# A change to a kernel

A Trainium2 kernel in Tile for eight cores. Each change is traced through the code before it is run; then its result is given, and at the end why.

## The inputs

From the reference program:

~~~python
kernel_name = 'mk_xattn_seq_d1_seqx_r2_9a43aa'
~~~

The reference program's inputs, by name, type and shape, before any split over the cores:

~~~text
x: bfloat16 [8, 512, 1024]
ctx_2048: bfloat16 [8, 512, 1024]
mask_Bx1xSxS2_ff0: bfloat16 [8, 1, 512, 512]
L0_xattn_Wq: bfloat16 [1024, 1024]
L0_xattn_bq: bfloat16 [1024]
L0_xattn_Wk: bfloat16 [1024, 256]
L0_xattn_bk: bfloat16 [256]
L0_xattn_Wv: bfloat16 [1024, 256]
L0_xattn_bv: bfloat16 [256]
L0_xattn_Wo: bfloat16 [1024, 1024]
L0_xattn_bo: bfloat16 [1024]
L0_xattn_gamma: bfloat16 [1024]
L0_xattn_beta: bfloat16 [1024]
~~~

## The kernel

This version passes the check below. Parts that the changes do not touch are left out, as marked.

~~~python
import concourse.bass as bass
import concourse.tile as tile
from concourse import mybir
from concourse.libnrt import (
    PhysicalAddress,
    get_dma_mask_from_physical,
    logical_to_physical_core_id,
)
from concourse.masks import make_identity
from contextlib import ExitStack
F32 = mybir.dt.float32
I32 = mybir.dt.int32
BF16 = mybir.dt.bfloat16
ACT = mybir.ActivationFunctionType
ALU = mybir.AluOpType
AX = mybir.AxisListType
ENG = mybir.EngineType
CORES = ("core_a", "core_b", "hbm")
def input_shard_spec():
    return {
        "x": (CORES, None, None),
        "ctx_2048": (CORES, None, None),
        "mask_Bx1xSxS2_ff0": (CORES, None, None, None),
    }
def kernel(tc, ins, outs):
# ... lines 26 to 35 left out
    SCALE = 1.0 / (32.0 ** 0.5)
    EPS = 1e-6
    outer, es = ExitStack(), ExitStack()
    P1 = outer.enter_context(tc.sbuf_pool(name="persist", bufs=1))
    with es:
        WK = es.enter_context(tc.sbuf_pool(name="work", bufs=2))
        PT = es.enter_context(tc.sbuf_pool(name="ptp", bufs=10))
        PS_S = es.enter_context(tc.psum_pool(name="ps_s", bufs=3))
        PS_M = es.enter_context(tc.psum_pool(name="ps_m", bufs=2))
        xT = P1.tile([128, 8, 512], BF16, name="xT")
        cT = P1.tile([128, 8, 512], BF16, name="cT")
        wq = P1.tile([128, 8, 1024], BF16, name="wq")
        wk = P1.tile([128, 8, 256], BF16, name="wk")
        wv = P1.tile([128, 8, 256], BF16, name="wv")
        wo = P1.tile([128, 8, 1024], BF16, name="wo")
        qT = P1.tile([128, 8, 512], BF16, name="qT")
        kT = P1.tile([128, 2, 512], BF16, name="kT")
        v1 = P1.tile([128, 4, 8, 33], BF16, name="v1")
        em = P1.tile([128, 4, 512], BF16, name="em")
        xr = P1.tile([128, 4, 1024], BF16, name="xr")
        brow = P1.tile([10, 128], BF16, name="brow")
        bqk = P1.tile([128, 10], F32, name="bqk")
        bqt, bkt = bqk[:, 0:8], bqk[:, 8:10]
        bvb = P1.tile([128, 256], BF16, name="bvb")
        bob = P1.tile([128, 1024], BF16, name="bob")
        gab = P1.tile([128, 1024], BF16, name="gab")
        beb = P1.tile([128, 1024], BF16, name="beb")
        ident = P1.tile([128, 128], BF16, name="ident")
        recip = P1.tile([128, 4, 32], F32, name="recip")
        nhalf = P1.tile([128, 1], F32, name="nhalf")
        arena = P1.tile([128, 28, 1024], BF16, name="arena")
        wqr = arena[:, 0:8, :]
        mk = arena[:, 8:10, :].rearrange("p a n -> p (a n)").rearrange("p (c l) -> p c l", c=4)
        cnt = P1.tile([128, 3], F32, name="cnt")
        csum = P1.tile([128, 1], F32, name="csum")
        good1 = P1.tile([128, 128], F32, name="good1")
        good = P1.tile([128, 129], BF16, name="good")
        mine = P1.tile([128, 1], F32, name="mine")
        every = P1.tile([16, 8, 1], F32, name="every")
        ones = P1.tile([128, 128], BF16, name="ones")
        bads = P1.tile([16, 1], F32, name="bads")
        badi = P1.tile([16, 1], I32, name="badi")
        zm = arena[:, 10:12, :].rearrange("p a n -> p (a n)").rearrange("p (c l) -> p c l", c=4)
        zero = P1.tile([128, 256], BF16, name="zero")
        nc.vector.memset(ones[:], 1.0)
        nc.vector.memset(zero[:], 0.0)
        nc.vector.memset(nhalf[:], -0.5)
        nc.vector.memset(v1[:, :, :, 32:33], 1.0)
        def wview(W, c0, c1, b0=0, b1=8):
            return W[b0 * 128:b1 * 128, c0:c1].rearrange("(b p) n -> p b n", p=128)
        nc.sync.dma_start_transpose(out=cT[:, :, 0:128], in_=ctx[0, 0:128])
# ... lines 87 to 107 left out
        nc.sync.dma_start(out=beb[:], in_=beta[:].partition_broadcast(128))
        make_identity(nc, ident[:])
        bank = ["m"]
        def misc(dt=F32, n=512):
            if bank[0] == "s":
                return PS_S.tile([128, 2 * n], dt, name="spt", tag="sp")[:, 0:n]
            return PS_M.tile([128, n], dt, name="misc", tag="misc")
        bps = []
        def bias_t():
            bps.append(misc(BF16, 1024))
            nc.tensor.transpose(bps[0][:, 0:10], brow[:], ident[0:10, 0:10])
        def bias_c():
            nc.vector.tensor_copy(out=bqk[:], in_=bps[0][:, 0:10])
        def mask_exp():
            nc.scalar.activation(em[:].rearrange("p c l -> p (c l)"), mk.rearrange("p c l -> p (c l)"), ACT.Exp)
        def perm_q(a, b2, engs):
            B = slice(b2 * 4, b2 * 4 + 4)
            src = wqr[:, B, a * 512:(a + 1) * 512].rearrange("p b (g j d) -> p b g j d", g=4, j=4)
            dst = wq[:, B, a * 512:(a + 1) * 512].rearrange("p b (j g d) -> p b g j d", g=4, j=4)
            for j in range(4):
                if engs[j] == "act":
                    nc.scalar.copy(dst[:, :, :, j, :], src[:, :, :, j, :])
                else:
                    eng = nc.vector if engs[j] == "dve" else nc.gpsimd
                    eng.tensor_copy(out=dst[:, :, :, j, :], in_=src[:, :, :, j, :])
        def evict_bias(dst, src, b, eng):
            if eng == "act":
                nc.scalar.activation(dst, src, ACT.Identity, bias=b, scale=1.0)
            else:
                nc.vector.tensor_scalar(out=dst, in0=src, scalar1=b, scalar2=None, op0=ALU.add)
        kps = {}
        def proj_k(a, c0, c1):
            kps[a, c0] = ps = misc()
            for b in range(8):
                nc.tensor.matmul(ps[:, 0:c1 - c0], wk[:, b, a * 128:(a + 1) * 128], cT[:, b, c0:c1],
                                 start=b == 0, stop=b == 7)
        def evict_k(a, c0, c1):
            nc.vector.tensor_scalar(out=kT[:, a, c0:c1], in0=kps[a, c0][:, 0:c1 - c0],
                                    scalar1=bkt[:, a:a + 1], scalar2=None, op0=ALU.add)
        qps = {}
        def proj_q(lc, a, j):
            L = slice(lc * 128, (lc + 1) * 128)
            if j == 0:
                qps[lc, a] = misc()
            for b in range(8):
                nc.tensor.matmul(qps[lc, a][:, j * 128:(j + 1) * 128],
                                 wq[:, b, a * 512 + j * 128:a * 512 + (j + 1) * 128], xT[:, b, L],
                                 start=b == 0, stop=b == 7)
        def evict_q(lc, a):
            L = slice(lc * 128, (lc + 1) * 128)
            nc.vector.tensor_tensor(out=qT[:, a * 4:a * 4 + 4, L],
                                    in0=qps[lc, a][:].rearrange("p (j l) -> p j l", j=4),
                                    in1=bqt[:, a * 4:a * 4 + 4].unsqueeze(2).to_broadcast([128, 4, 128]),
                                    op=ALU.add)
        vps = {}
        def proj_v(c):
            vps[c] = ps = misc()
            for b in range(8):
                nc.tensor.matmul(ps[:, 0:256], cT[:, b, c * 128:(c + 1) * 128], wv[:, b, :], start=b == 0, stop=b == 7)
        def evict_v(c):
            nc.vector.tensor_tensor(out=v1[:, c, :, 0:32], in0=vps[c][:, 0:256].rearrange("p (g d) -> p g d", d=32),
                                    in1=bvb[:].rearrange("p (g d) -> p g d", d=32), op=ALU.add)
        pts = {}
        sps = {}
        def burst(k):
            lc, a, c = bursts[k]
            L = slice(lc * 128, (lc + 1) * 128)
            pts[lc, a, c] = PT.tile([128, 4, 512], BF16, name="pt", tag="pt")
            for g in range(4):
                if g % 2 == 0:
                    sps[k, g // 2] = sp = PS_S.tile([128, 1024], F32, name="sp", tag="sp")
                r = slice(32 * g, 32 * g + 32)
                nc.tensor.matmul(sp[:, g % 2 * 512:g % 2 * 512 + 512], kT[r, a, c * 128:(c + 1) * 128],
                                 qT[r, a * 4:a * 4 + 4, L], start=True, stop=True)
        def expo(k, g):
            nc.scalar.activation(pts[bursts[k]][:, 2 * g:2 * g + 2, :].rearrange("p g n -> p (g n)"), sps[k, g][:],
                                 ACT.Exp, scale=SCALE)
        def mult(k, eng, g0=0, g1=4):
            lc, a, c = bursts[k]
            L = slice(lc * 128, (lc + 1) * 128)
            v = pts[lc, a, c][:, g0:g1, :].rearrange("p g (j l) -> p (g j) l", j=4)
            e = em[:, c, L].unsqueeze(1).to_broadcast([128, 4 * (g1 - g0), 128])
            eng.tensor_tensor(out=v, in0=v, in1=e, op=ALU.mult)
        os_, pvs = {}, {}
        def pv(lc, a, gp, half):
            if half == 0:
                pvs[lc, a, gp] = misc()
            ps = pvs[lc, a, gp]
            g = gp * 2 + half
            for j in range(4):
                hh = half * 4 + j
                for c in range(4):
                    nc.tensor.matmul(ps[:, hh * 33:hh * 33 + 33],
                                     pts[lc, a, c][:, g, j * 128:(j + 1) * 128], v1[:, c, a * 4 + g, :],
                                     start=c == 0, stop=c == 3)
        def pv_last(gp, c0, c1):
            if c0 == 0:
                pvs[3, 1, gp] = misc()
            for hh in range(8):
                g, j = gp * 2 + hh // 4, hh % 4
                for c in range(c0, c1):
                    nc.tensor.matmul(pvs[3, 1, gp][:, hh * 33:hh * 33 + 33],
                                     pts[3, 1, c][:, g, j * 128:(j + 1) * 128], v1[:, c, 4 + g, :],
                                     start=c == 0 and hh == 0, stop=c == 3 and hh == 7)
        def otr_last(gp):
            tps[3, 1, gp] = tp = misc(BF16, 1024)
            for b in range(2):
                nc.tensor.transpose(tp[:, b * 128:(b + 1) * 128],
                                    os_[3][:, 512 + (gp * 2 + b) * 128:512 + (gp * 2 + b + 1) * 128], ident[:])
        def evict_t_last(gp):
            if 3 not in oTs:
                oTs[3] = WK.tile([128, 8, 128], BF16, name="oT", tag="oT")
            nc.vector.tensor_copy(out=oTs[3][:, 4 + gp * 2:6 + gp * 2, :].rearrange("p b l -> p (b l)"),
                                  in_=tps[3, 1, gp][:, 0:256])
        def resid_last(n):
            ops[3, n] = misc()
            nc.tensor.matmul(ops[3, n][:], ident[:], xr[:, 3, n * 512:(n + 1) * 512], start=True, stop=False)
        def stat_last(n):
            if 3 not in sts:
                sts[3] = WK.tile([128, 2, 6], F32, name="st", tag="st")
            nc.vector.bn_stats(out=sts[3][:, n, :], in_=ops[3, n][:])
        def center_last(n):
            N = slice(n * 512, (n + 1) * 512)
            if n == 0:
                yos[3] = WK.tile([128, 1024], BF16, name="yo", tag="yo", bufs=4)
                ys[3] = WK.tile([128, 1024], BF16, name="y", tag="y")
            nc.vector.scalar_tensor_tensor(out=ys[3][:, N], in0=ops[3, n][:], scalar=mvs[3][:, 0:1], in1=gab[:, N],
                                           op0=ALU.subtract, op1=ALU.mult)
        def affine_last(n):
            N = slice(n * 512, (n + 1) * 512)
            nc.vector.scalar_tensor_tensor(out=yos[3][:, N], in0=ys[3][:, N], scalar=rss[3][:], in1=beb[:, N],
                                           op0=ALU.mult, op1=ALU.add)
        def filler():
            nc.tensor.matmul(misc()[:, 0:256], zero[:, 0:128], zero[:], start=True, stop=True)
        def evict_o(lc, a, gp):
            if lc not in os_:
                os_[lc] = WK.tile([128, 1024], BF16, name="o", tag="o")
            h0 = a * 16 + gp * 8
            pvv = pvs[lc, a, gp][:, 0:264].rearrange("p (h e) -> p h e", e=33)
            nc.vector.reciprocal(recip[:, lc, h0:h0 + 8], pvv[:, :, 32])
            nc.vector.tensor_tensor(out=os_[lc][:, h0 * 32:(h0 + 8) * 32].rearrange("p (h d) -> p h d", d=32),
                                    in0=pvv[:, :, 0:32],
                                    in1=recip[:, lc, h0:h0 + 8].unsqueeze(2).to_broadcast([128, 8, 32]),
                                    op=ALU.mult)
        oTs, ys, sts, tps = {}, {}, {}, {}
        def otr(lc, a):
            tps[lc, a] = tp = misc(BF16, 1024)
            for b in range(4):
                nc.tensor.transpose(tp[:, b * 128:(b + 1) * 128],
                                    os_[lc][:, a * 512 + b * 128:a * 512 + (b + 1) * 128], ident[:])
        def evict_t(lc, a):
            if lc not in oTs:
                oTs[lc] = WK.tile([128, 8, 128], BF16, name="oT", tag="oT")
            nc.vector.tensor_copy(out=oTs[lc][:, a * 4:a * 4 + 4, :].rearrange("p b l -> p (b l)"),
                                  in_=tps[lc, a][:, 0:512])
        ops = {}
        def oproj(lc, n, b0):
            N = slice(n * 512, (n + 1) * 512)
            if b0 == 0 and lc < 3:
                ops[lc, n] = misc()
            for b in range(b0, b0 + 2):
                nc.tensor.matmul(ops[lc, n][:], oTs[lc][:, b, :], wo[:, b, N], start=b == 0 and lc < 3, stop=b == 7)
        def resid(lc, n):
            N = slice(n * 512, (n + 1) * 512)
            if lc not in ys:
                ys[lc] = WK.tile([128, 1024], BF16, name="y", tag="y")
                sts[lc] = WK.tile([128, 2, 6], F32, name="st", tag="st")
            nc.vector.tensor_tensor(out=ys[lc][:, N], in0=ops[lc, n][:], in1=xr[:, lc, N], op=ALU.add)
        def stat(lc, n):
            nc.vector.bn_stats(out=sts[lc][:, n, :], in_=ys[lc][:, n * 512:(n + 1) * 512])
        mvs, ves, rss, yos = {}, {}, {}, {}
        def aggr(lc):
            mvs[lc] = WK.tile([128, 2], F32, name="mv", tag="mv")
            ves[lc] = WK.tile([128, 1], F32, name="ve", tag="ve")
            nc.vector.bn_aggr(out=mvs[lc][:], in_=sts[lc][:].rearrange("p a b -> p (a b)"))
            nc.vector.tensor_scalar(out=ves[lc][:], in0=mvs[lc][:, 1:2], scalar1=EPS, scalar2=None, op0=ALU.add)
        def rstd(lc):
            rss[lc] = WK.tile([128, 1], F32, name="rs", tag="rs")
            nc.gpsimd.tensor_tensor(out=rss[lc][:], in0=ves[lc][:], in1=nhalf[:], op=ALU.pow)
        def norm(lc):
            yos[lc] = WK.tile([128, 1024], BF16, name="yo", tag="yo", bufs=4)
            nc.vector.tensor_scalar(out=yos[lc][:], in0=ys[lc][:], scalar1=mvs[lc][:, 0:1], scalar2=rss[lc][:],
                                    op0=ALU.subtract, op1=ALU.mult)
        def scale_g(lc, eng):
            eng.tensor_tensor(out=yos[lc][:], in0=yos[lc][:], in1=gab[:], op=ALU.mult)
        def shift_b(lc, eng):
            eng.tensor_tensor(out=yos[lc][:], in0=yos[lc][:], in1=beb[:], op=ALU.add)
        def guard_m(i):
            op0, lim = [(ALU.is_gt, -200.0), (ALU.is_lt, -80.0), (ALU.is_gt, 16.0)][i]
            nc.vector.tensor_scalar(out=zm, in0=mk, scalar1=lim, scalar2=0.0, op0=op0, op1=ALU.add,
                                    accum_out=cnt[:, i:i + 1])
        def guard_mc():
            nc.vector.tensor_reduce(out=csum[:], in_=cnt[:], op=ALU.add, axis=AX.X)
            nc.vector.tensor_scalar(out=good[:, 128:129], in0=csum[:], scalar1=2048.0, scalar2=None, op0=ALU.is_equal)
        def guard_r(h0, h1):
            r = recip[:].rearrange("p c h -> p (c h)")[:, h0:h1]
            nc.vector.tensor_scalar(out=good1[:, h0:h1], in0=r, scalar1=2.0 ** -60, scalar2=None, op0=ALU.is_ge)
            nc.vector.scalar_tensor_tensor(out=good[:, h0:h1], in0=r, scalar=2.0 ** 60, in1=good1[:, h0:h1],
                                           op0=ALU.is_le, op1=ALU.mult)
        gps = []
        def guard_mm():
            gps.append(misc())
            nc.tensor.matmul(gps[0][:, 0:129], ones[:], good[:], start=True, stop=True)
        def guard_sum():
            nc.vector.tensor_reduce(out=mine[:], in_=gps[0][:, 0:129], op=ALU.add, axis=AX.X)
        def guard_send():
            cc = coll["cc"]
            cc.remote_dma_broadcast_einops(every[:], mine[0:16, :], remote_sem=cc.sems[5], repeat="R p f -> S p R f")
        def guard_all():
            coll["cc"].wait_inc(coll["cc"].sems[5], 16, acquire=[every[:]])
            nc.gpsimd.tensor_tensor(out=bads[:], in0=every[:, 0, :], in1=every[:, 1, :], op=ALU.add)
            for r in range(2, 8):
                nc.gpsimd.tensor_tensor(out=bads[:], in0=bads[:], in1=every[:, r, :], op=ALU.add)
            nc.gpsimd.tensor_scalar(out=badi[:], in0=bads[:], scalar1=-1.0, scalar2=8.0 * 128 * 129, op0=ALU.mult,
                                    op1=ALU.add)
        coll = {}
        def send(lc):
            yo = yos[lc]
            cc = coll["cc"]
            R = slice(lc * 128, (lc + 1) * 128)
            parts = [(lc, 0, 1024)] if lc < 3 else [(3, 0, 512), (4, 512, 1024)]
            for arm in tc.SwitchCoreId([ENG.Pool, ENG.SP], n=256):
                rank = arm.logical % 8
                root = logical_to_physical_core_id(arm.logical - rank, arm.node_id_4, trn_type="TRN2")
                if rank != 0:
                    pa = PhysicalAddress.from_phys(root, node_id=arm.node_id_4)
                    slot = (rank - 1) * 4 + lc
                    mask_bits = get_dma_mask_from_physical(arm.pa.phys, root)
                    for s, c0, c1 in parts:
                        cc.remote_dma(
                            arena[:, slot, c0:c1], yo[:, c0:c1], remote_sem=cc.sems[s], pid=pa.pnc,
                            routing_id=pa.rid, dma_engine_mask=mask_bits, local_sem=cc.sems[6])
                    if lc == 3:
                        cc.wait_inc(cc.sems[6], 5 * bin(mask_bits).count("1"), block_collective=True,
                                    acquire_for_writing=[yos[c][:] for c in range(4)])
                else:
                    inc = 0
                    for r in range(1, 8):
                        src = logical_to_physical_core_id(arm.logical + r, arm.node_id_4, trn_type="TRN2")
                        inc += bin(get_dma_mask_from_physical(src, root)).count("1")
                    if lc == 0:
                        cc.wait_entry_barrier(synchronizes=[arena[:]])
                    for s, c0, c1 in parts:
                        nc.sync.dma_start(out=out[0, R, c0:c1], in_=yo[:, c0:c1])
                    for s, c0, c1 in parts:
                        av = arena[:].rearrange("p (r c) n -> p r c n", c=4)[:, :, lc, c0:c1]
                        cc.wait_inc(cc.sems[s], inc, acquire=[av])
                        nc.sync.dma_start(out=out[1:8, R, c0:c1].rearrange("r p f -> p r f"), in_=av)
        units = [(0, 0), (1, 0), (0, 1), (1, 1), (2, 0), (2, 1), (3, 0), (3, 1)]
        bursts = [(lc, a, c) for lc, a in units for c in range(4)]
        pos = {u: i for i, u in enumerate(units)}
        LAST = 31
        todo = {}
        POOLX = {0, 8, 12, 16, 20, 24, 28}
        POOLN = {0}
        PRIO = {}
        def op(key, eng, dur, deps, prio, f, *args, take=None, give=None):
            todo[key] = dict(key=key, eng=eng, dur=dur, deps=deps, prio=prio + PRIO.get(key, 0.0), f=f, args=args, take=take, give=give)
        arrive = {"cT0": 3.5, "wk": 4.9, "cT1": 5.9, "br": 6.0, "cT2": 7.7, "wv": 9.3, "bvb": 9.5, "wq0": 11.1,
                  "wq1": 12.7, "x0": 13.6, "x1": 14.5, "mk": 16.4, "wqB": 19.6, "x2": 21.4, "xr": 24.6, "bo": 25.4,
                  "wo": 31.8, "gam": 32.6, "be": 33.4}
        for a in range(2):
# ... lines 370 to 384 left out
        for u, (lc, a) in enumerate(units):
# ... lines 386 to 391 left out
            for c in range(4):
                k = 4 * u + c
                op(("s", k), "pe", 0.47, [("qe", lc, a), ("ke", a, min(c, 2))] + ([("s", k - 1)] if k else []),
                   0, burst, k, take="s")
                for g in range(2):
                    op(("e", k, g), "act", 0.902,
                       [("s", k)] + ([("e", k, g - 1)] if g else []) +
                       ([("w", k - 10)] if k >= 10 and g == 0 else []), k, expo, k, g, give="s")
                if k == 31:
                    for gp in range(2):
                        op(("x", k, gp), "dve", 0.6, [("e", k, gp), "mc"], -0.4, mult, k, nc.vector,
                           2 * gp, 2 * gp + 2)
                        op(("pv", lc, a, gp, 0), "pe", 0.6, [("x", 28 + cc) for cc in range(3)], 31 + gp / 2.0,
                           pv_last, gp, 0, 3, take="m")
                        op(("pv", lc, a, gp, 1), "pe", 0.19, [("x", k, gp), ("pv", lc, a, gp, 0)], -3,
                           pv_last, gp, 3, 4)
                        op(("oe", lc, a, gp), "dve", 0.58, [("pv", lc, a, gp, 1)], -2, evict_o, lc, a, gp, give=1)
                        op(("t", lc, a, gp), "pe", 0.13, [("oe", lc, a, gp)], -3, otr_last, gp, take="m")
                        op(("te", lc, a, gp), "dve", 0.2, [("t", lc, a, gp)], -3, evict_t_last, gp, give=1)
                    continue
                xe, xd, xv = ("pool", 4.0, nc.gpsimd) if k in POOLX else ("dve", 1.13, nc.vector)
                op(("x", k), xe, xd, [("e", k, 1), "mc"], 1 + k / 1000.0, mult, k, xv)
            for gp in range(0 if last else 2):
                for h in range(2):
                    op(("pv", lc, a, gp, h), "pe", 0.39,
                       [("x", 4 * u + c) for c in range(4)] + [("ve", c) for c in range(4)] +
                       ([("pv", lc, a, gp, 0)] if h else []), 4 * u + 5 + gp / 2.0,
                       pv, lc, a, gp, h, take=None if h else "m")
                op(("oe", lc, a, gp), "dve", 0.58, [("pv", lc, a, gp, 1)], 0, evict_o, lc, a, gp, give=1)
# ... lines 421 to 424 left out
        for lc in range(4):
            ub = pos[lc, 1]
            op(("xa", lc), "pool", 2.07, ["xr", "bo"], 3 + lc, lambda lc: nc.gpsimd.tensor_tensor(
                out=xr[:, lc, :], in0=xr[:, lc, :], in1=bob[:], op=ALU.add), lc)
        for lc in range(3):
            ub = pos[lc, 1]
            for n in range(2):
                for b in range(0, 8, 2):
                    op(("o", lc, n, b), "pe", 0.53,
                       [("te", lc, 0), ("te", lc, 1)] +
                       ([("o", lc, n, b - 2)] if b else [("o", lc, 0, 6)] if n else []),
                       (4 * ub + 8 if lc < 2 else 30.6) + n / 10.0, oproj, lc, n, b, take=None if b else "m")
                op(("y", lc, n), "dve", 0.6, [("o", lc, n, 6), ("xa", lc)], -0.2, resid, lc, n, give=1)
                op(("st", lc, n), "dve", 0.6, [("y", lc, n)], 0.9 if lc < 2 else 1.0285, stat, lc, n)
            ln = 0.9 if lc < 2 else 1.0285
            op(("ag", lc), "dve", 0.28, [("st", lc, 0), ("st", lc, 1)], ln, aggr, lc)
            op(("rs", lc), "pool", 0.51, [("ag", lc)], 0, rstd, lc)
            op(("nm", lc), "dve", 0.45, [("rs", lc)], ln, norm, lc)
            e, ev, ed = ("pool", nc.gpsimd, 2.07) if lc in POOLN else ("dve", nc.vector, 0.6)
            op(("ga", lc), e, ed, [("nm", lc), "gam"], ln, scale_g, lc, ev)
            op(("be", lc), e, ed, [("ga", lc), "be"], ln, shift_b, lc, ev)
            op(("sd", lc), "pool", 0.3, [("be", lc)], 0, send, lc)
        for n in range(2):
            op(("r", 3, n), "pe", 0.27, [("xa", 3), ("te", 3, 0)], 32, resid_last, n, take="m")
# ... lines 449 to 452 left out
            op(("st", 3, n), "dve", 0.6, [("o", 3, n, 6)], -1, stat_last, n)
        op(("ag", 3), "dve", 0.28, [("st", 3, 0), ("st", 3, 1)], 0, aggr, 3)
        op(("rs", 3), "pool", 0.51, [("ag", 3)], 0, rstd, 3)
        for n in range(2):
            op(("nm", 3, n), "dve", 0.65, [("ag", 3), "gam"], 0.5 + n, center_last, n)
            op(("af", 3, n), "dve", 0.65, [("nm", 3, n), ("rs", 3), "be"], n, affine_last, n)
        op(("sd", 3), "pool", 0.3, [("af", 3, 0), ("af", 3, 1)], 0, send, 3)
# ... lines 460 to 467 left out
        op("gb", "pool", 0.3, [("sd", 3), "gs"], 0, guard_send)
        op("ga", "pool", 0.3, ["gb"], 0, guard_all)
        end = dict(arrive)
        LAT = {"pe": 0.2, "act": 0.15, "dve": 0.15, "pool": 0.15}
        free = {"s": 3, "m": 2}
# ... lines 473 to 479 left out
        def bank_of(key):
            n = {"q": 3, "pv": 4, "o": 3, "r": 3}.get(key[0]) if type(key) is tuple else None
            return (("o",) if key[0] == "r" else (key[0],)) + tuple(key[1:n]) if n else key
        def wdone(k):
            lc, a, c = bursts[k]
            return max((end.get(("pv", lc, a, gp, 1), 1e9) for gp in range(2)))
        def ready(o):
            for d in o["deps"]:
                if d[0] == "w":
                    if type(d) is tuple and wdone(d[1]) > t:
                        return False
                    if type(d) is tuple:
                        continue
                src = todo_eng.get(d)
                lag = LAT.get(src, 0.0) if src != o["eng"] else 0.13 if src == "dve" else 0.0
                if end.get(d, 1e9) + lag > t:
                    return False
            return True
        todo_eng = {k: o["eng"] for k, o in todo.items()}
        by_eng = {e: {k: o for k, o in todo.items() if o["eng"] == e} for e in busy}
        while todo:
# ... lines 501 to 503 left out
            for e in ("act", "pool", "dve", "pe"):
# ... lines 505 to 507 left out
                if e == "pe":
                    tailed = ("s", LAST) not in todo or ("s", 0) in todo
                    s = [o for o in cand if o["take"] == "s"]
                    if s:
                        soon = free["s"] + sum(1 for g in gives if g[1] == "s" and g[0] <= t + 0.04)
                        if soon >= 2:
# ... lines 514 to 517 left out
                    held = sum(1 for kk in end if kk[0] == "o" and kk[3] == 0 and kk[1] < 3 and ("o", kk[1], kk[2], 6) not in end)
# ... lines 519 to 536 left out
                if o["take"] == "s":
                    free["s"] -= 2
# ... lines 539 to 555 left out
    with outer:
        bad = nc.values_load(badi[0:1, 0:1], min_val=-8 * 128 * 129, max_val=8 * 128 * 129)
        with tc.If(bad != 0, preferred_fallthrough_block=False):
            inner = ExitStack()
            with inner:
                W = inner.enter_context(tc.sbuf_pool(name="slow", bufs=2))
                PA = inner.enter_context(tc.psum_pool(name="slow_a", bufs=2))
                PB = inner.enter_context(tc.psum_pool(name="slow_b", bufs=2))
                PC = inner.enter_context(tc.psum_pool(name="slow_c", bufs=2))
                full = [arena[:, 0:8, :], arena[:, 8:16, :], arena[:, 16:24, :], wq[:]]
                yo = xT[:].rearrange("p (c t) n -> p c (t n)", c=4)
                for lc in range(4):
                    L = slice(lc * 128, (lc + 1) * 128)
                    mrow = W.tile([128, 512], BF16, name="mrow", tag="mrow")
                    nc.sync.dma_start(out=mrow[:], in_=mask[0, 0, L, :])
                    ao = W.tile([128, 1024], BF16, name="ao", tag="ao")
                    for h in range(32):
                        a, g, j = h // 16, h // 4 % 4, h % 4
                        r = slice(32 * g, 32 * g + 32)
                        sp = PA.tile([128, 512], F32, name="ssp", tag="ssp")
                        nc.tensor.matmul(sp[:], qT[r, a * 4 + j, L], kT[r, a, :], start=True, stop=True)
                        t = W.tile([128, 512], F32, name="ts", tag="ts")
                        nc.vector.scalar_tensor_tensor(out=t[:], in0=sp[:], scalar=SCALE, in1=mrow[:], op0=ALU.mult,
                                                       op1=ALU.add)
                        mx = W.tile([128, 1], F32, name="mx", tag="mx")
                        nc.vector.tensor_reduce(out=mx[:], in_=t[:], op=ALU.max, axis=AX.X)
                        nc.vector.tensor_scalar(out=t[:], in0=t[:], scalar1=mx[:], scalar2=None, op0=ALU.subtract)
                        p = W.tile([128, 512], BF16, name="p", tag="p")
                        nc.scalar.activation(p[:], t[:], ACT.Exp)
                        tp = PB.tile([128, 512], BF16, name="stp", tag="stp")
                        for c in range(4):
                            nc.tensor.transpose(tp[:, c * 128:(c + 1) * 128], p[:, c * 128:(c + 1) * 128], ident[:])
                        pT = W.tile([128, 512], BF16, name="pT", tag="pT")
                        nc.vector.tensor_copy(out=pT[:], in_=tp[:])
                        pvp = PC.tile([128, 512], F32, name="spv", tag="spv")
# ... lines 591 to 593 left out
                        rc = W.tile([128, 1], F32, name="rc", tag="rc")
# ... lines 595 to 597 left out
                    aT = W.tile([128, 8, 128], BF16, name="aT", tag="aT")
                    for hf in range(2):
                        tp = PB.tile([128, 512], BF16, name="stp", tag="stp")
# ... lines 601 to 604 left out
                    y = W.tile([128, 1024], F32, name="sy", tag="sy")
                    st = W.tile([128, 2, 6], F32, name="sst", tag="sst")
                    for n in range(2):
                        N = slice(n * 512, (n + 1) * 512)
                        op_ = PA.tile([128, 512], F32, name="ssp", tag="ssp")
# ... lines 610 to 613 left out
                    mv = W.tile([128, 2], F32, name="smv", tag="smv")
                    rs = W.tile([128, 1], F32, name="srs", tag="srs")
# ... lines 616 to 622 left out
                with tc.collective(replica_groups=[list(range(8))], shared_outs=[arena[:], wq[:]], sems=4) as cc:
# ... lines 624 to 626 left out
                    for lc in range(4):
                        cc.wait_inc(cc.sems[lc], 16, acquire=[full[lc]])
                for lc in range(4):
                    nc.sync.dma_start(out=out[:, lc * 128:(lc + 1) * 128, :].rearrange("r p f -> p r f"), in_=full[lc])
~~~

## The check

Each version is built for the chip and then run in the instruction-level simulator with its race detector on. The run must end, and the outputs must be finite and agree with the reference within bounds. A version can fail by a data race, a semaphore race, a deadlock, NaN or inf, wrong values, a read of memory that it has not written, or a refusal by the build. The simulator fills memory that was never written with NaN and refuses most reads of bytes that still belong to an earlier tile. Tile gives a tile its slot at its first write; tiles of one tag take their slots in the order in which the code first writes them, while other ready work may be reordered; a deadlock over slots is found when the kernel is built.

## Change 1, to the kernel above

~~~diff
--- before.py
+++ after.py
@@ -65,7 +65,7 @@
         nhalf = P1.tile([128, 1], F32, name="nhalf")
         arena = P1.tile([128, 28, 1024], BF16, name="arena")
         wqr = arena[:, 0:8, :]
-        mk = arena[:, 8:10, :].rearrange("p a n -> p (a n)").rearrange("p (c l) -> p c l", c=4)
+        mk = wk[:].rearrange("p b n -> p (b n)").rearrange("p (c l) -> p c l", c=4)
         cnt = P1.tile([128, 3], F32, name="cnt")
         csum = P1.tile([128, 1], F32, name="csum")
         good1 = P1.tile([128, 128], F32, name="good1")
@@ -76,6 +76,7 @@
         bads = P1.tile([16, 1], F32, name="bads")
         badi = P1.tile([16, 1], I32, name="badi")
         zm = arena[:, 10:12, :].rearrange("p a n -> p (a n)").rearrange("p (c l) -> p c l", c=4)
+        ident_s = P1.tile([128, 128], BF16, name="ident_s")
         zero = P1.tile([128, 256], BF16, name="zero")
         nc.vector.memset(ones[:], 1.0)
         nc.vector.memset(zero[:], 0.0)
@@ -107,6 +108,7 @@
         nc.sync.dma_start(out=gab[:], in_=gamma[:].partition_broadcast(128))
         nc.sync.dma_start(out=beb[:], in_=beta[:].partition_broadcast(128))
         make_identity(nc, ident[:])
+        nc.vector.tensor_scalar(out=ident_s[:], in0=ident[:], scalar1=1.0 / SCALE, scalar2=None, op0=ALU.mult)
         bank = ["m"]
         def misc(dt=F32, n=512):
             if bank[0] == "s":
@@ -169,16 +171,21 @@
                                     in1=bvb[:].rearrange("p (g d) -> p g d", d=32), op=ALU.add)
         pts = {}
         sps = {}
-        def burst(k):
+        def burst(k, gp=None):
             lc, a, c = bursts[k]
             L = slice(lc * 128, (lc + 1) * 128)
-            pts[lc, a, c] = PT.tile([128, 4, 512], BF16, name="pt", tag="pt")
-            for g in range(4):
-                if g % 2 == 0:
-                    sps[k, g // 2] = sp = PS_S.tile([128, 1024], F32, name="sp", tag="sp")
+            gps_ = range(2) if gp is None else [gp]
+            if 0 in gps_:
+                pts[lc, a, c] = PT.tile([128, 4, 512], BF16, name="pt", tag="pt")
+            for h in gps_:
+                sps[k, h] = PS_S.tile([128, 1024], F32, name="sp", tag="sp")
+                for i in range(2 if gp is not None else 0):
+                    nc.tensor.matmul(sps[k, h][:, i * 512:i * 512 + 512], ident_s[:],
+                                     mk[:, c, L].unsqueeze(1).to_broadcast([128, 4, 128]), start=True, stop=False)
+            for g in [2 * h + i for h in gps_ for i in range(2)]:
                 r = slice(32 * g, 32 * g + 32)
-                nc.tensor.matmul(sp[:, g % 2 * 512:g % 2 * 512 + 512], kT[r, a, c * 128:(c + 1) * 128],
-                                 qT[r, a * 4:a * 4 + 4, L], start=True, stop=True)
+                nc.tensor.matmul(sps[k, g // 2][:, g % 2 * 512:g % 2 * 512 + 512], kT[r, a, c * 128:(c + 1) * 128],
+                                 qT[r, a * 4:a * 4 + 4, L], start=gp is None, stop=True)
         def expo(k, g):
             nc.scalar.activation(pts[bursts[k]][:, 2 * g:2 * g + 2, :].rearrange("p g n -> p (g n)"), sps[k, g][:],
                                  ACT.Exp, scale=SCALE)
@@ -217,15 +224,25 @@
         def evict_t_last(gp):
             if 3 not in oTs:
                 oTs[3] = WK.tile([128, 8, 128], BF16, name="oT", tag="oT")
-            nc.vector.tensor_copy(out=oTs[3][:, 4 + gp * 2:6 + gp * 2, :].rearrange("p b l -> p (b l)"),
-                                  in_=tps[3, 1, gp][:, 0:256])
-        def resid_last(n):
-            ops[3, n] = misc()
-            nc.tensor.matmul(ops[3, n][:], ident[:], xr[:, 3, n * 512:(n + 1) * 512], start=True, stop=False)
-        def stat_last(n):
-            if 3 not in sts:
-                sts[3] = WK.tile([128, 2, 6], F32, name="st", tag="st")
-            nc.vector.bn_stats(out=sts[3][:, n, :], in_=ops[3, n][:])
+            nc.scalar.copy(oTs[3][:, 4 + gp * 2:6 + gp * 2, :].rearrange("p b l -> p (b l)"),
+                           tps[3, 1, gp][:, 0:256])
+        def resid_pe(lc, n):
+            ops[lc, n] = misc()
+            nc.tensor.matmul(ops[lc, n][:], ident[:], xr[:, lc, n * 512:(n + 1) * 512], start=True, stop=False)
+        def stat_pe(lc, n):
+            if lc not in sts:
+                sts[lc] = WK.tile([128, 2, 6], F32, name="st", tag="st")
+            nc.vector.bn_stats(out=sts[lc][:, n, :], in_=ops[lc, n][:])
+        nbs = {}
+        def nbias(lc):
+            nbs[lc] = WK.tile([128, 1], F32, name="nb", tag="nb")
+            nc.vector.tensor_scalar(out=nbs[lc][:], in0=mvs[lc][:, 0:1], scalar1=rss[lc][:], scalar2=-1.0,
+                                    op0=ALU.mult, op1=ALU.mult)
+        def norm_act(lc, n):
+            if n == 0:
+                yos[lc] = WK.tile([128, 1024], BF16, name="yo", tag="yo", bufs=4)
+            nc.scalar.activation(yos[lc][:, n * 512:(n + 1) * 512], ops[lc, n][:], ACT.Identity, bias=nbs[lc][:],
+                                 scale=rss[lc][:])
         def center_last(n):
             N = slice(n * 512, (n + 1) * 512)
             if n == 0:
@@ -263,10 +280,10 @@
         ops = {}
         def oproj(lc, n, b0):
             N = slice(n * 512, (n + 1) * 512)
-            if b0 == 0 and lc < 3:
+            if b0 == 0 and lc < 2:
                 ops[lc, n] = misc()
             for b in range(b0, b0 + 2):
-                nc.tensor.matmul(ops[lc, n][:], oTs[lc][:, b, :], wo[:, b, N], start=b == 0 and lc < 3, stop=b == 7)
+                nc.tensor.matmul(ops[lc, n][:], oTs[lc][:, b, :], wo[:, b, N], start=b == 0 and lc < 2, stop=b == 7)
         def resid(lc, n):
             N = slice(n * 512, (n + 1) * 512)
             if lc not in ys:
@@ -278,12 +295,11 @@
         mvs, ves, rss, yos = {}, {}, {}, {}
         def aggr(lc):
             mvs[lc] = WK.tile([128, 2], F32, name="mv", tag="mv")
-            ves[lc] = WK.tile([128, 1], F32, name="ve", tag="ve")
             nc.vector.bn_aggr(out=mvs[lc][:], in_=sts[lc][:].rearrange("p a b -> p (a b)"))
-            nc.vector.tensor_scalar(out=ves[lc][:], in0=mvs[lc][:, 1:2], scalar1=EPS, scalar2=None, op0=ALU.add)
         def rstd(lc):
             rss[lc] = WK.tile([128, 1], F32, name="rs", tag="rs")
-            nc.gpsimd.tensor_tensor(out=rss[lc][:], in0=ves[lc][:], in1=nhalf[:], op=ALU.pow)
+            nc.gpsimd.tensor_scalar(out=rss[lc][:], in0=mvs[lc][:, 1:2], scalar1=EPS, scalar2=-0.5, op0=ALU.add,
+                                    op1=ALU.pow)
         def norm(lc):
             yos[lc] = WK.tile([128, 1024], BF16, name="yo", tag="yo", bufs=4)
             nc.vector.tensor_scalar(out=yos[lc][:], in0=ys[lc][:], scalar1=mvs[lc][:, 0:1], scalar2=rss[lc][:],
@@ -321,11 +337,12 @@
             nc.gpsimd.tensor_scalar(out=badi[:], in0=bads[:], scalar1=-1.0, scalar2=8.0 * 128 * 129, op0=ALU.mult,
                                     op1=ALU.add)
         coll = {}
-        def send(lc):
+        def send(lc, half=None):
             yo = yos[lc]
             cc = coll["cc"]
             R = slice(lc * 128, (lc + 1) * 128)
             parts = [(lc, 0, 1024)] if lc < 3 else [(3, 0, 512), (4, 512, 1024)]
+            now = parts if half is None else parts[half:half + 1]
             for arm in tc.SwitchCoreId([ENG.Pool, ENG.SP], n=256):
                 rank = arm.logical % 8
                 root = logical_to_physical_core_id(arm.logical - rank, arm.node_id_4, trn_type="TRN2")
@@ -333,11 +350,11 @@
                     pa = PhysicalAddress.from_phys(root, node_id=arm.node_id_4)
                     slot = (rank - 1) * 4 + lc
                     mask_bits = get_dma_mask_from_physical(arm.pa.phys, root)
-                    for s, c0, c1 in parts:
+                    for s, c0, c1 in now:
                         cc.remote_dma(
                             arena[:, slot, c0:c1], yo[:, c0:c1], remote_sem=cc.sems[s], pid=pa.pnc,
                             routing_id=pa.rid, dma_engine_mask=mask_bits, local_sem=cc.sems[6])
-                    if lc == 3:
+                    if half == 1:
                         cc.wait_inc(cc.sems[6], 5 * bin(mask_bits).count("1"), block_collective=True,
                                     acquire_for_writing=[yos[c][:] for c in range(4)])
                 else:
@@ -347,9 +364,9 @@
                         inc += bin(get_dma_mask_from_physical(src, root)).count("1")
                     if lc == 0:
                         cc.wait_entry_barrier(synchronizes=[arena[:]])
-                    for s, c0, c1 in parts:
+                    for s, c0, c1 in now:
                         nc.sync.dma_start(out=out[0, R, c0:c1], in_=yo[:, c0:c1])
-                    for s, c0, c1 in parts:
+                    for s, c0, c1 in parts if half != 0 else []:
                         av = arena[:].rearrange("p (r c) n -> p r c n", c=4)[:, :, lc, c0:c1]
                         cc.wait_inc(cc.sems[s], inc, acquire=[av])
                         nc.sync.dma_start(out=out[1:8, R, c0:c1].rearrange("r p f -> p r f"), in_=av)
@@ -360,9 +377,14 @@
         todo = {}
         POOLX = {0, 8, 12, 16, 20, 24, 28}
         POOLN = {0}
+        PEM = {4, 13, 22, 28, 30, 31}
         PRIO = {}
         def op(key, eng, dur, deps, prio, f, *args, take=None, give=None):
             todo[key] = dict(key=key, eng=eng, dur=dur, deps=deps, prio=prio + PRIO.get(key, 0.0), f=f, args=args, take=take, give=give)
+        def scores(k):
+            return [("s", k, 0), ("s", k, 1)] if k in PEM else [("s", k)]
+        def masked(k):
+            return [("e", k, 0), ("e", k, 1)] if k in PEM else [("x", k)]
         arrive = {"cT0": 3.5, "wk": 4.9, "cT1": 5.9, "br": 6.0, "cT2": 7.7, "wv": 9.3, "bvb": 9.5, "wq0": 11.1,
                   "wq1": 12.7, "x0": 13.6, "x1": 14.5, "mk": 16.4, "wqB": 19.6, "x2": 21.4, "xr": 24.6, "bo": 25.4,
                   "wo": 31.8, "gam": 32.6, "be": 33.4}
@@ -391,30 +413,38 @@
             last = u == 7
             for c in range(4):
                 k = 4 * u + c
-                op(("s", k), "pe", 0.47, [("qe", lc, a), ("ke", a, min(c, 2))] + ([("s", k - 1)] if k else []),
-                   0, burst, k, take="s")
+                prev = scores(k - 1)[-1:] if k else []
+                dep = [("qe", lc, a), ("ke", a, min(c, 2))]
+                if k in PEM:
+                    for g in range(2):
+                        op(("s", k, g), "pe", 0.95, dep + ["mk"] + (scores(k)[:1] if g else prev), 0, burst, k, g,
+                           take="s")
+                else:
+                    op(("s", k), "pe", 0.47, dep + prev, 0, burst, k, take="s")
                 for g in range(2):
                     op(("e", k, g), "act", 0.902,
-                       [("s", k)] + ([("e", k, g - 1)] if g else []) +
+                       [scores(k)[g if k in PEM else 0]] + ([("e", k, g - 1)] if g else []) +
                        ([("w", k - 10)] if k >= 10 and g == 0 else []), k, expo, k, g, give="s")
                 if k == 31:
                     for gp in range(2):
-                        op(("x", k, gp), "dve", 0.6, [("e", k, gp), "mc"], -0.4, mult, k, nc.vector,
-                           2 * gp, 2 * gp + 2)
-                        op(("pv", lc, a, gp, 0), "pe", 0.6, [("x", 28 + cc) for cc in range(3)], 31 + gp / 2.0,
+                        if k not in PEM:
+                            op(("x", k, gp), "dve", 0.6, [("e", k, gp), "mc"], -0.4, mult, k, nc.vector,
+                               2 * gp, 2 * gp + 2)
+                        op(("pv", lc, a, gp, 0), "pe", 0.6, masked(28) + masked(29) + masked(30), 31 + gp / 2.0,
                            pv_last, gp, 0, 3, take="m")
-                        op(("pv", lc, a, gp, 1), "pe", 0.19, [("x", k, gp), ("pv", lc, a, gp, 0)], -3,
-                           pv_last, gp, 3, 4)
+                        op(("pv", lc, a, gp, 1), "pe", 0.19,
+                           [("e" if k in PEM else "x", k, gp), ("pv", lc, a, gp, 0)], -3, pv_last, gp, 3, 4)
                         op(("oe", lc, a, gp), "dve", 0.58, [("pv", lc, a, gp, 1)], -2, evict_o, lc, a, gp, give=1)
                         op(("t", lc, a, gp), "pe", 0.13, [("oe", lc, a, gp)], -3, otr_last, gp, take="m")
-                        op(("te", lc, a, gp), "dve", 0.2, [("t", lc, a, gp)], -3, evict_t_last, gp, give=1)
+                        op(("te", lc, a, gp), "act", 0.27, [("t", lc, a, gp)], -3, evict_t_last, gp, give=1)
                     continue
-                xe, xd, xv = ("pool", 4.0, nc.gpsimd) if k in POOLX else ("dve", 1.13, nc.vector)
-                op(("x", k), xe, xd, [("e", k, 1), "mc"], 1 + k / 1000.0, mult, k, xv)
+                if k not in PEM:
+                    xe, xd, xv = ("pool", 4.0, nc.gpsimd) if k in POOLX else ("dve", 1.13, nc.vector)
+                    op(("x", k), xe, xd, [("e", k, 1), "mc"], 1 + k / 1000.0, mult, k, xv)
             for gp in range(0 if last else 2):
                 for h in range(2):
                     op(("pv", lc, a, gp, h), "pe", 0.39,
-                       [("x", 4 * u + c) for c in range(4)] + [("ve", c) for c in range(4)] +
+                       [d for c in range(4) for d in masked(4 * u + c)] + [("ve", c) for c in range(4)] +
                        ([("pv", lc, a, gp, 0)] if h else []), 4 * u + 5 + gp / 2.0,
                        pv, lc, a, gp, h, take=None if h else "m")
                 op(("oe", lc, a, gp), "dve", 0.58, [("pv", lc, a, gp, 1)], 0, evict_o, lc, a, gp, give=1)
@@ -426,37 +456,50 @@
             ub = pos[lc, 1]
             op(("xa", lc), "pool", 2.07, ["xr", "bo"], 3 + lc, lambda lc: nc.gpsimd.tensor_tensor(
                 out=xr[:, lc, :], in0=xr[:, lc, :], in1=bob[:], op=ALU.add), lc)
-        for lc in range(3):
+        for lc in range(2):
             ub = pos[lc, 1]
             for n in range(2):
                 for b in range(0, 8, 2):
                     op(("o", lc, n, b), "pe", 0.53,
                        [("te", lc, 0), ("te", lc, 1)] +
                        ([("o", lc, n, b - 2)] if b else [("o", lc, 0, 6)] if n else []),
-                       (4 * ub + 8 if lc < 2 else 30.6) + n / 10.0, oproj, lc, n, b, take=None if b else "m")
+                       4 * ub + 8 + n / 10.0, oproj, lc, n, b, take=None if b else "m")
                 op(("y", lc, n), "dve", 0.6, [("o", lc, n, 6), ("xa", lc)], -0.2, resid, lc, n, give=1)
-                op(("st", lc, n), "dve", 0.6, [("y", lc, n)], 0.9 if lc < 2 else 1.0285, stat, lc, n)
-            ln = 0.9 if lc < 2 else 1.0285
-            op(("ag", lc), "dve", 0.28, [("st", lc, 0), ("st", lc, 1)], ln, aggr, lc)
+                op(("st", lc, n), "dve", 0.6, [("y", lc, n)], 0.9, stat, lc, n)
+            op(("ag", lc), "dve", 0.08, [("st", lc, 0), ("st", lc, 1)], 0.9, aggr, lc)
             op(("rs", lc), "pool", 0.51, [("ag", lc)], 0, rstd, lc)
-            op(("nm", lc), "dve", 0.45, [("rs", lc)], ln, norm, lc)
+            op(("nm", lc), "dve", 0.45, [("rs", lc)], 0.9, norm, lc)
+        for n in range(2):
+            op(("r", 2, n), "pe", 0.27, [("xa", 2), ("te", 2, 0)] + ([("o", 2, 0, 6)] if n else []), 30.6 + n / 10.0,
+               resid_pe, 2, n, take="m")
+            for b in range(0, 8, 2):
+                op(("o", 2, n, b), "pe", 0.53, [("te", 2, 0), ("te", 2, 1), ("o", 2, n, b - 2) if b else ("r", 2, n)],
+                   30.6 + n / 10.0, oproj, 2, n, b)
+            op(("st", 2, n), "dve", 0.6, [("o", 2, n, 6)], 0.9, stat_pe, 2, n)
+            op(("nm", 2, n), "act", 0.48, [("nb", 2), ("o", 2, n, 6)] + ([("nm", 2, 0)] if n else []), 40 + n,
+               norm_act, 2, n, give=1)
+        op(("ag", 2), "dve", 0.08, [("st", 2, 0), ("st", 2, 1)], 0.9, aggr, 2)
+        op(("rs", 2), "pool", 0.51, [("ag", 2)], 0, rstd, 2)
+        op(("nb", 2), "dve", 0.07, [("rs", 2)], 0.5, nbias, 2)
+        for lc in range(3):
+            nm = [("nm", lc)] if lc < 2 else [("nm", 2, 0), ("nm", 2, 1)]
             e, ev, ed = ("pool", nc.gpsimd, 2.07) if lc in POOLN else ("dve", nc.vector, 0.6)
-            op(("ga", lc), e, ed, [("nm", lc), "gam"], ln, scale_g, lc, ev)
-            op(("be", lc), e, ed, [("ga", lc), "be"], ln, shift_b, lc, ev)
+            op(("ga", lc), e, ed, nm + ["gam"], 0.9, scale_g, lc, ev)
+            op(("be", lc), e, ed, [("ga", lc), "be"], 0.9, shift_b, lc, ev)
             op(("sd", lc), "pool", 0.3, [("be", lc)], 0, send, lc)
         for n in range(2):
-            op(("r", 3, n), "pe", 0.27, [("xa", 3), ("te", 3, 0)], 32, resid_last, n, take="m")
+            op(("r", 3, n), "pe", 0.27, [("xa", 3), ("te", 3, 0)], 32, resid_pe, 3, n, take="m")
             for b in range(0, 8, 2):
                 dep = [("o", 3, n, b - 2)] if b else [("r", 3, n)]
                 op(("o", 3, n, b), "pe", 0.53, dep + [("te", 3, 0) if b < 4 else ("te", 3, 1, b // 2 - 2)],
                    32 if b < 4 else -2, oproj, 3, n, b)
-            op(("st", 3, n), "dve", 0.6, [("o", 3, n, 6)], -1, stat_last, n)
-        op(("ag", 3), "dve", 0.28, [("st", 3, 0), ("st", 3, 1)], 0, aggr, 3)
+            op(("st", 3, n), "dve", 0.6, [("o", 3, n, 6)], -1, stat_pe, 3, n)
+        op(("ag", 3), "dve", 0.08, [("st", 3, 0), ("st", 3, 1)], 0, aggr, 3)
         op(("rs", 3), "pool", 0.51, [("ag", 3)], 0, rstd, 3)
         for n in range(2):
-            op(("nm", 3, n), "dve", 0.65, [("ag", 3), "gam"], 0.5 + n, center_last, n)
-            op(("af", 3, n), "dve", 0.65, [("nm", 3, n), ("rs", 3), "be"], n, affine_last, n)
-        op(("sd", 3), "pool", 0.3, [("af", 3, 0), ("af", 3, 1)], 0, send, 3)
+            op(("nm", 3, n), "dve", 0.66, [("ag", 3), "gam"], 0.5 + n, center_last, n)
+            op(("af", 3, n), "dve", 0.66, [("nm", 3, n), ("rs", 3), "be"], n, affine_last, n)
+            op(("sd", 3, n), "pool", 0.3, [("af", 3, n)] + ([("sd", 3, 0)] if n else []), 0, send, 3, n)
         for i in range(3):
             op(("g", i), "dve", 1.14, ["mk"], 1.3, guard_m, i)
         op("g4", "dve", 0.2, [("g", i) for i in range(3)], 1.3, guard_mc)
@@ -465,7 +508,7 @@
         op("gl", "dve", 0.25, [("oe", 3, a, gp) for a in range(2) for gp in range(2)], -0.5, guard_r, 96, 128)
         op("gm", "pe", 0.15, ["gl", "gr", "g4"], -3, guard_mm, take="m")
         op("gs", "dve", 0.25, ["gm"], -0.5, guard_sum, give=1)
-        op("gb", "pool", 0.3, [("sd", 3), "gs"], 0, guard_send)
+        op("gb", "pool", 0.3, [("sd", 3, 1), "gs"], 0, guard_send)
         op("ga", "pool", 0.3, ["gb"], 0, guard_all)
         end = dict(arrive)
         LAT = {"pe": 0.2, "act": 0.15, "dve": 0.15, "pool": 0.15}
@@ -506,16 +549,17 @@
                     continue
                 cand = [o for o in by_eng[e].values() if ready(o)]
                 if e == "pe":
-                    tailed = ("s", LAST) not in todo or ("s", 0) in todo
+                    tailed = scores(LAST)[-1] not in todo or scores(0)[0] in todo
                     s = [o for o in cand if o["take"] == "s"]
                     if s:
                         soon = free["s"] + sum(1 for g in gives if g[1] == "s" and g[0] <= t + 0.04)
-                        if soon >= 2:
+                        if soon >= 3 - len(s[0]["args"]):
                             cand = s
                         else:
                             cand = [o for o in cand if o["take"] != "s"]
                     nm = free["m"] + (free["s"] if tailed else 0)
-                    held = sum(1 for kk in end if kk[0] == "o" and kk[3] == 0 and kk[1] < 3 and ("o", kk[1], kk[2], 6) not in end)
+                    held = sum(1 for kk in end if kk[0] == "o" and kk[3] == 0 and kk[1] < 2 and ("o", kk[1], kk[2], 6) not in end)
+                    held += sum(1 for n in range(2) if ("r", 2, n) in end and ("o", 2, n, 6) not in end)
                     held += sum(1 for kk in end if kk[0] == "q" and kk[3] == 0 and ("q", kk[1], kk[2], 3) not in end)
                     cand = [o for o in cand if o["take"] != "m" or
                             (nm >= 1 and (tailed or held == 0 or o["key"][0] not in "qor"))]
@@ -535,7 +579,7 @@
                     recent.append((t, {"k": 1024, "v": 2048, "q": 1024, "s": 512, "pv": 528, "t": 512, "o": 1024,
                                        "r": 512}.get(o["key"][0], 128)))
                 if o["take"] == "s":
-                    free["s"] -= 2
+                    free["s"] -= 3 - len(o["args"])
                 elif o["take"] == "m":
                     o["pool"] = held_in[bank_of(o["key"])] = "m" if free["m"] > 0 else "s"
                     free[o["pool"]] -= 1
~~~

### Trace

1. The diff in order.
- `mk` moves from `arena[:, 8:10, :]` to a view of `wk` (8*256 = 4*512 = 2048 bf16, 4096 B per partition).
- `ident_s` is a new [128,128] bf16 tile, filled by VectorE from `ident`.
- `burst` can issue half a burst, with mask matmuls first.
- `evict_t_last` moves to ScalarE. `resid_pe`, `stat_pe`, `nbias` and `norm_act` serve lc 2; `oproj` starts its group only for lc < 2.
- `aggr` drops `ves`; `rstd` is one GpSimd `tensor_scalar`.
- `send` gets halves for lc 3.
- `PEM`, `scores` and `masked` rewrite the op graph; the scheduler's slot counts follow.

2. SBUF space, since `mk` and `ident_s` change the layout. Persistent tiles in bytes per partition: xT 8192, cT 8192, wq 16384, wk 4096, wv 4096, wo 16384, qT 8192, kT 2048, v1 2112, em 4096, xr 8192, arena 57344, bob/gab/beb 6144, bvb 512, the rest about 2900 with `ident_s`. That is about 148,900. PT adds 10*4096 = 40,960. WK adds 2*(2048*3 + about 70) + 4*2048, about 20,520. The total is about 210,400 against about 212,800. Removing tag `ve` and adding `nb` cancel. It fits, with about 2.4 KiB over for rounding of small tiles.

3. Score accumulation. For k = 4, half 0: `sps[4, 0]` is [128,1024] F32, two banks. For i = 0, 1 a matmul with `start=True, stop=False` fills 512 columns from `ident_s` and `mk[:, c, L]` broadcast to 4x128. Then g = 0, 1 add `kT`/`qT` products with `start=gp is None`, which is False. Each bank has one group, opened and then added to. The Trainium skill's PSUM page says a first matmul clears bits over its own 2 KiB bank, so bank 1's start leaves bank 0's bits alone. TensorE matmuls complete in program order. The mask term is mk/SCALE, and `expo` multiplies by SCALE, giving exp(SCALE*s + mk). For 31, half 1, the same holds with g = 2, 3. Non-PEM k keep `start=True` and the `mult`. The arithmetic is right if `mk` holds the mask.

4. Does every PEM burst skip the multiplication, and does every consumer wait on the right key? `masked(4)` gives the two `e` keys; `masked(5)` gives `("x", 5)`. Op `x` is not created for k in PEM, and k = 31 with PEM skips its `x` halves, while `pv` half 1 depends on `("e", 31, gp)`. `POOLX` holds 28, which is in PEM and so unused. No key is left dangling.

5. Half bursts take one `s` slot: `len(args)` is 2, so `free["s"] -= 1`; a full burst has one arg and takes 2. Each `expo` gives one back. `PS_S` has 3 buffers, so the accounting agrees.

6. lc 2 banks: `resid_pe(2, n)` opens `ops[2, n]` with `start=True`, and `oproj` adds with start False and stop at b = 7. `stat_pe` and `norm_act` read the bank afterwards, both following `("o", 2, n, 6)`. `norm_act` computes y*rs + (-mean*rs), which is the same normalisation. How `give=1` finds the bank for `("nm", 2, n)`, whose first dependency is `("nb", 2)`, lies in lines left out.

7. New operands: `nbias` has a pointer scalar and an immediate, all in SBUF. `rstd` on GpSimd reads `mvs`, in SBUF, so PSUM is not touched. `norm_act` reads PSUM on ScalarE with [128,1] bias and scale. `evict_t_last` on ScalarE reads bf16 PSUM and writes SBUF. All are placements the memory rules allow.

8. `send(3, 0)` then `send(3, 1)`. Non-root: half 0 sends part s = 3, half 1 sends s = 4 and waits. Local count: three sends for lc 0..2 plus two halves make 5, matching `5 * bin(mask_bits)...`. Root: half 0 only stores its own columns; half 1 iterates `parts` and waits on sems 3 and 4. lc < 3 has half None and receives as before. `("sd", 3, 1)` follows `("sd", 3, 0)`. The waits balance.

9. `mk` now shares bytes with `wk`. Who writes those bytes, and when, relative to the readers of `wk`? The readers are `proj_k`: `wk[:, b, a * 128:(a + 1) * 128]` for a = 0, 1, b = 0..7. They are emitted by the scheduler loop, far below the load block. The mask load itself is in the left-out lines. What the printed lines show: `arrive` lists `"wk": 4.9` and `"mk": 16.4` as plain arrivals, with `end = dict(arrive)` and no op that issues a load; the list's order ends in `"gam"`, `"be"`, and the printed loads of `gab` and `beb` close the load block before `make_identity`. So the loads are traced up front, with `mk` among them, after `wk`.

10. Does Tile's dependency tracking rescue the order? It orders accesses as the code writes them: load `wk`, load `mk` over the same bytes (write after write), then `proj_k` reads. The read is tied to the last write, which is the mask. The modelled times (K projection before 16.4) do not matter, because the read is later in the code than both writes. There is no race, since every pair is ordered. But all sixteen weight slices per context chunk are mask rows instead of Wk.

11. Consequence: for a = 0, b = 0 the stationary operand is mask columns 0..127 of chunk 0, and for a = 1, b = 7 columns 384..511 of chunk 3. `kT` becomes mask times context plus bias. Every score uses it. Could the guard divert to a correct answer? The slow path reads the same `kT`, so it inherits the wrong keys. With moderate mask values the softmax stays finite.

12. Weighing: the slot, semaphore, accumulation and `send` changes close. The aliasing of `mk` on `wk` fails on every schedule if the mask load stands in the load block, as the arrival table indicates; only a hidden load placed after `proj_k` would save it. The forecast is finite outputs that disagree with the reference, because the keys are projected with the mask in place of Wk.

Verdict before the run: it gives wrong values (chance of passing: 23 in 100).

### Result

The version was refused by the build.

~~~text
AssertionError: tensor_scalar on nc.gpsimd: op0=add and op1=pow must each be one of bypass, add, subtract, mult, max, min, is_equal, is_gt, is_ge, is_le, is_lt, the Pool engine's TENSOR_SCALAR op set (neuron-cc: NCC_IXCG966 "Instruction engine check failed (Pool)"; a bit-vector op pair is a Vector-engine-only form there, NCC_IBIR766). not_equal and the bit-vector ops run on nc.vector.tensor_scalar; divide, pow, mod and abs_max on neither engine's tensor_scalar
~~~

## Trying a fix

The build refuses `rstd`: the change made it one `nc.gpsimd.tensor_scalar` with `op0=ALU.add, op1=ALU.pow`. The Pool set in the message has add but no pow, and pow is on neither engine's `tensor_scalar`; the older form, `tensor_tensor` with `nhalf`, passed. A repair can keep EPS and pow on Pool without `ves`: add into `rss`, then pow in place. Steps 9 to 11 name a second fault behind it: the mask load, likely in the left-out load block, overwrites `wk` before `proj_k`. Moving `mk` wholly back to `arena` would leave late bursts reading received slots, and by the sizes another 4096 bytes do not fit. So the load goes to `arena`, and an op `mw` copies it over `wk` after every `ke`, for bursts and guard. `("nm", 2, n)` gives a bank, likely found through its first dependency as in the other giving ops, so `("o", 2, n, 6)` goes first.

~~~diff
--- before.py
+++ after.py
@@ -66,5 +66,8 @@
         arena = P1.tile([128, 28, 1024], BF16, name="arena")
         wqr = arena[:, 0:8, :]
-        mk = wk[:].rearrange("p b n -> p (b n)").rearrange("p (c l) -> p c l", c=4)
+        mk = arena[:, 8:10, :].rearrange("p a n -> p (a n)").rearrange("p (c l) -> p c l", c=4)
+        mks = wk[:].rearrange("p b n -> p (b n)").rearrange("p (c l) -> p c l", c=4)
+        def mask_keep():
+            nc.vector.tensor_copy(out=mks, in_=mk)
         cnt = P1.tile([128, 3], F32, name="cnt")
         csum = P1.tile([128, 1], F32, name="csum")
@@ -182,5 +185,5 @@
                 for i in range(2 if gp is not None else 0):
                     nc.tensor.matmul(sps[k, h][:, i * 512:i * 512 + 512], ident_s[:],
-                                     mk[:, c, L].unsqueeze(1).to_broadcast([128, 4, 128]), start=True, stop=False)
+                                     mks[:, c, L].unsqueeze(1).to_broadcast([128, 4, 128]), start=True, stop=False)
             for g in [2 * h + i for h in gps_ for i in range(2)]:
                 r = slice(32 * g, 32 * g + 32)
@@ -299,6 +302,6 @@
         def rstd(lc):
             rss[lc] = WK.tile([128, 1], F32, name="rs", tag="rs")
-            nc.gpsimd.tensor_scalar(out=rss[lc][:], in0=mvs[lc][:, 1:2], scalar1=EPS, scalar2=-0.5, op0=ALU.add,
-                                    op1=ALU.pow)
+            nc.gpsimd.tensor_scalar(out=rss[lc][:], in0=mvs[lc][:, 1:2], scalar1=EPS, scalar2=None, op0=ALU.add)
+            nc.gpsimd.tensor_tensor(out=rss[lc][:], in0=rss[lc][:], in1=nhalf[:], op=ALU.pow)
         def norm(lc):
             yos[lc] = WK.tile([128, 1024], BF16, name="yo", tag="yo", bufs=4)
@@ -311,5 +314,5 @@
         def guard_m(i):
             op0, lim = [(ALU.is_gt, -200.0), (ALU.is_lt, -80.0), (ALU.is_gt, 16.0)][i]
-            nc.vector.tensor_scalar(out=zm, in0=mk, scalar1=lim, scalar2=0.0, op0=op0, op1=ALU.add,
+            nc.vector.tensor_scalar(out=zm, in0=mks, scalar1=lim, scalar2=0.0, op0=op0, op1=ALU.add,
                                     accum_out=cnt[:, i:i + 1])
         def guard_mc():
@@ -418,5 +421,5 @@
                 if k in PEM:
                     for g in range(2):
-                        op(("s", k, g), "pe", 0.95, dep + ["mk"] + (scores(k)[:1] if g else prev), 0, burst, k, g,
+                        op(("s", k, g), "pe", 0.95, dep + ["mw"] + (scores(k)[:1] if g else prev), 0, burst, k, g,
                            take="s")
                 else:
@@ -477,5 +480,5 @@
                    30.6 + n / 10.0, oproj, 2, n, b)
             op(("st", 2, n), "dve", 0.6, [("o", 2, n, 6)], 0.9, stat_pe, 2, n)
-            op(("nm", 2, n), "act", 0.48, [("nb", 2), ("o", 2, n, 6)] + ([("nm", 2, 0)] if n else []), 40 + n,
+            op(("nm", 2, n), "act", 0.48, [("o", 2, n, 6), ("nb", 2)] + ([("nm", 2, 0)] if n else []), 40 + n,
                norm_act, 2, n, give=1)
         op(("ag", 2), "dve", 0.08, [("st", 2, 0), ("st", 2, 1)], 0.9, aggr, 2)
@@ -502,5 +505,6 @@
             op(("sd", 3, n), "pool", 0.3, [("af", 3, n)] + ([("sd", 3, 0)] if n else []), 0, send, 3, n)
         for i in range(3):
-            op(("g", i), "dve", 1.14, ["mk"], 1.3, guard_m, i)
+            op(("g", i), "dve", 1.14, ["mw"], 1.3, guard_m, i)
+        op("mw", "dve", 0.7, ["mk"] + [("ke", a, i) for a in range(2) for i in range(3)], -1, mask_keep)
         op("g4", "dve", 0.2, [("g", i) for i in range(3)], 1.3, guard_mc)
         op("gr", "dve", 0.35, [("oe", lc, a, gp) for lc in range(3) for a in range(2) for gp in range(2)], 1.03,
~~~

Pool now gets only add in `tensor_scalar` and pow in `tensor_tensor`, a form that already passed. The copy is written after all K projections, so `wk` holds weights for them and the mask for bursts 4 to 31, and no tile is added. The risks are the left-out scheduler lines: an op order that stalls on `mw`, a bank found in another way, or the tight SBUF total. A pass is somewhat more likely than not. Chance of passing: 66 in 100.

The patched version passed the check.

The run confirms that the patched version builds and agrees with the reference; it was not run on a chip. Splitting `rstd` cures the fault, and `ves` stays gone. The cost is a second Pool instruction and a VectorE copy of the mask. The overlay and bank causes guess at left-out lines, and no run tested `mw` or the reordered dependencies alone. "Pool now gets only add in `tensor_scalar`" is false: `badi` uses `op0=ALU.mult`.

## Why change 1 failed

The rule that decides comes from the message: an instruction form has its own operation set on each engine, and both operations of a `tensor_scalar` on Pool must belong to it. `op1` alone breaks it here, and moving the instruction to `nc.vector` would not have helped. Before the change a VectorE `tensor_scalar` did the add into `ves`, and the power stood in a GpSimd `tensor_tensor` against `nhalf`, a form that built.

On a chip. The build refuses this version, so no program exists and nothing reaches a chip.

The trace in hindsight. Step 7 went wrong. It said of `rstd` "on GpSimd reads `mvs`, in SBUF, so PSUM is not touched" and closed the new operands as "placements the memory rules allow". It tested memory and never asked whether `tensor_scalar` takes `pow`. Step 12 then forecast wrong values, from steps 9 to 11, where the build refuses the version. Step 2 has a slip that changes nothing: its WK expression comes to about 20,620, not 20,520. Every other printed `tensor_scalar` on either engine uses add, subtract, mult or comparisons, and `pow` stood only in `tensor_tensor`, so the fused form had no precedent in the kernel.

Steps 9 to 11, the overlay of `mk` on `wk`, were never run as traced: the build stopped the failing version, and the patched version moves the load back to `arena`. They rest on a left-out mask load, and step 9's "after `wk`" was inferred from `arrive`, a table of modelled times. So the pass does not show whether the overlay alone would have given wrong values. Step 3's mask matmuls did run in the patched version, reading the copy `mks`, and the outputs agreed with the reference.

To carry over. When a change writes a `tensor_scalar`, moves it to another engine or fuses operations into it, check each of its operations against the set allowed for that instruction on that engine, besides the memory of its operands. A `pow` that builds as `tensor_tensor` is no evidence for `tensor_scalar`.
